# A change to a kernel

A Trainium2 kernel in raw Bass. Each change is traced through the code before it is run; then its result is given, and at the end why.

## The inputs

From the reference program:

~~~python
kernel_name = 'mk_early_fusion_d1_tok_img1024_r4_38bcdd'
~~~

The reference program's inputs, by name, type and shape:

~~~text
x: float32 [64, 3, 84, 84]
txt: float32 [64, 77, 256]
L0_tok_W: float32 [768, 256]
L0_attn_Wq: float32 [256, 256]
L0_attn_Wk: float32 [256, 256]
L0_attn_Wv: float32 [256, 256]
L0_attn_gq: float32 [16]
L0_attn_gk: float32 [16]
L0_attn_Wo: float32 [256, 256]
L0_attn_bo: float32 [256]
L0_attn_ln_w: float32 [256]
L0_attn_ln_b: float32 [256]
L0_ffn_Wg: float32 [256, 8]
L0_ffn_W1: float32 [8, 256, 1024]
L0_ffn_b1: float32 [8, 1024]
L0_ffn_W2: float32 [8, 1024, 256]
L0_ffn_b2: float32 [8, 256]
~~~

## The kernel

This version passes the check below. Parts that the changes do not touch are left out, as marked.

~~~python
from contextlib import ExitStack
import numpy as np
import concourse.bass as bass
from concourse import mybir
F32 = mybir.dt.float32
BF16 = mybir.dt.bfloat16
I32 = mybir.dt.int32
U32 = mybir.dt.uint32
ALU = mybir.AluOpType
ACT = mybir.ActivationFunctionType
AX = mybir.AxisListType
P = 128
B, C_IN, IMG, PATCH = 64, 3, 84, 16
GRID = IMG // PATCH
N_PATCH = GRID * GRID
N_TXT = 77
N = N_PATCH + N_TXT
D = 256
KC = D // P
FLAT = C_IN * PATCH * PATCH
FLATC = FLAT // P
TOKENS = B * N
HEADS, HD = 16, 16
THRESH, SHARP = 0.29514, 15.0
LN_EPS, NORM_EPS = 1e-05, 1e-12
E, F = 8, 1024
FC = F // P
CAP = 2 * 2 * TOKENS // E
PAIR = 2
# ... lines 30 to 35 stand in the diff
GATE_AT, OUT_AT, BIASES = 2 * D, 2 * D + 2 * HEADS, 2 * D + 2 * HEADS + D
WCH = 1024
WCHUNKS = 2 * E * KC
TILE, PARTS = 256, 2
FULL, HALVES = 50, 9
TILES = FULL + HALVES
assert 2 * FULL + HALVES == 2 * TOKENS // P + E - 1 and HALVES >= E
CENTRE = TOKENS
ROWS = 2 * TOKENS
# ... lines 45 to 49 left out
    def __init__(self, eng, sem, per_round=0):
        self.eng, self.sem, self.n, self.base, self.per_round = eng, sem, 0, 0, per_round
    def mark(self, ins):
        self.n += 1
        return ins.then_inc(self.sem, 1)
    def settle(self):
        self.eng.wait_ge(self.sem, self.base + self.n)
    def do(self, ins):
        self.mark(ins)
        self.settle()
# ... lines 60 to 64 left out
    at = steps.n if steps else 0
# ... lines 66 to 72 left out
        steps.base, steps.n = 0, at + steps.per_round * rounds
    for s in range(loop_from + unroll * rounds, total):
        slot(s, s % unroll, known(s))
def wait_before_dma(eng, past, *waits):
    values = [v if isinstance(v, int) else eng.to_reg(v) for _, v in waits]
    eng.wait_ge(*past)
    for (sem, _), value in zip(waits, values):
        eng.wait_ge(sem, value)
def in_turn(steps, *chains):
    left = [(chain, 0) for chain in chains]
    while left:
        going = []
        for chain, last in left:
# ... lines 86 to 89 left out
        left = going
# ... lines 91 to 94 left out
        yield steps.mark(nc.vector.scalar_tensor_tensor(out=t, in0=t, scalar=-0.5, in1=x, op0=ALU.mult, op1=ALU.mult))
        last = nc.vector.scalar_tensor_tensor(out=y, in0=t, scalar=1.5, in1=y, op0=ALU.add, op1=ALU.mult)
        yield steps.mark(last) if n < NEWTON_ROUNDS - 1 else last.then_inc(done, 1)
def prepare_and_tokenise(nc, m, dram):
    DEPTH, LOADS = 4, -(-B * N_PATCH // P)
    width = lambda c: min(P, B * N_PATCH - P * c)
    with ExitStack() as ctx:
        sb = lambda n, s, d: ctx.enter_context(nc.sbuf_tensor(n, s, d))
        sem = lambda n: ctx.enter_context(nc.semaphore(n))
# ... lines 104 to 117 left out
        bias = sb("bias", [P, E * D // P], F32)
# ... lines 119 to 125 left out
        ps_tok = [ctx.enter_context(nc.psum_tensor(f"ps_tok{i}", [P, 512], F32)) for i in range(2)]
        ps_bias = ctx.enter_context(nc.psum_tensor("ps_bias", [P, 512], F32))
# ... lines 128 to 224 left out
        def _(dve):
# ... lines 226 to 281 left out
            for c in range(1, LOADS):
# ... lines 283 to 294 left out
                    copy_constants()
                if c == 10:
# ... lines 297 to 372 stand in the diff
        pb = lambda n: ctx.enter_context(nc.psum_tensor(n, [P, 512], F32))
        h = sb("h", [P, 2, PAIR, D], F32)
# ... lines 375 to 378 left out
        inv = sb("inv", [P, 2, NCOLS], F32)
        inv_t = sb("inv_t", [P, NCOLS], F32)
# ... lines 381 to 386 stand in the diff
        odd_qT = sb("odd_qT", [P, PAIR, KC, N], F32)
        ln_scale = sb("ln_scale", [P, PAIR], F32)
        ln_undo = sb("ln_undo", [P, RING, PAIR], F32)
        x2_shift = sb("x2_shift", [P, PAIR], F32)
# ... lines 391 to 397 left out
        h2 = sb("h2", [P, 2, PAIR, D], F32)
        x2T = sb("x2T", [P, PAIR, KC, N], F32)
        w_stage = sb("w_stage", [P, 2, WCH], F32)
        logits = sb("logits", [P, GB, E], F32)
        mask1 = sb("mask1", [P, GB, E], F32)
        mask2 = sb("mask2", [P, GB, E], F32)
        ex = sb("ex", [P, GB, E], F32)
        sg = sb("sg", [P, 2, GB, E], F32)
        top = sb("top", [P, GB, 8], F32)
# ... lines 407 to 413 stand in the diff
        bT, bQK0, bQK1, bV, bKT, bC = [pb(n) for n in ("bT", "bQK0", "bQK1", "bV", "bKT", "bC")]
        bS = ctx.enter_context(nc.psum_tensor("bS", [P, 2, 512], F32))
        bQK = [bQK0, bQK1]
        xT_ps = bT[:, 0:PAIR * KC * N].rearrange("p (b k n) -> p b k n", b=PAIR, k=KC)
# ... lines 418 to 429 stand in the diff
        out_stored = [sem(f"out_stored{i}") for i in range(2)]
        block = ctx.enter_context(nc.Block())
        late = lambda x, n: x >= n
        def known(s):
            return lambda lag, count: 0 <= s - lag < count
# ... lines 435 to 440 stand in the diff
        def txt_of(s):
            v = dram["txt"].rearrange("(g b) n d -> g n b d", b=PAIR)
            return v[bass.ds(s, 1)].rearrange("o n b d -> (o n) b d")
        def rows_of(t, s):
            v = t[0:TOKENS, :].rearrange("(g b n) d -> g n b d", b=PAIR, n=N)
            return v[bass.ds(s, 1)].rearrange("o n b d -> (o n) b d")
        @block.sync
        def _(sp):
# ... lines 449 to 453 left out
            def slot(s, k, ok):
                o = s - OUT
                if ok(0, SLOTS):
                    if late(s, 2):
                        sp.wait_ge(q["w_hi_ready"], s - 1)
                        sp.wait_ge(q["w_lo_ready"], s - 1)
                    sp.dma_start(w_stage[:, s % 2], dram["w_ffn"][bass.ds(s, 1)].rearrange("o p c -> p (o c)")).then_inc(w_loaded[s % 2], 16)
                if ok(OUT, SLOTS):
                    sp.wait_ge(q["h2_ready"], o + 1)
                    sp.dma_start(rows_of(dram["out"], o), h2[0:N, o % 2]).then_inc(out_stored[o % 2], 16)
                if ok(OUT - 1, SLOTS):
# ... lines 465 to 471 stand in the diff
            run(sp, slot)
# ... lines 473 to 478 stand in the diff
                for b in range(PAIR):
                    for kc in range(KC):
                        mm = nc.tensor.transpose(xT_ps[:, b, kc, :], src[0:N, b, kc * P:(kc + 1) * P], m.ident_f[0:N, 0:N])
                mm.then_inc(done, 1)
            def product(out, at, b, hi, lo, cols, first=True):
                parts = [(x, w, kc) for kc in range(KC) for x, w in ((0, hi), (1, hi), (0, lo))]
                for i, (x, w, kc) in enumerate(parts):
                    mm = nc.tensor.matmul(out, x1T[:, at, b, x, kc, :], w[:, kc, cols], start=first and i == 0, stop=i == len(parts) - 1,
                                          skip_group_check=not first)
                return mm
            def exact(out, lhsT, b, w, cols, first=True):
# ... lines 490 to 504 stand in the diff
                def turn(b):
                    n = 2 * a + b
                    pe.wait_ge(q["qn_ready"], n + 1)
                    if late(n, 1):
                        pe.wait_ge(q["qkT_ready"], n)
                    for c in range(2 * KC):
                        mm = nc.tensor.transpose(qkT_ps[:, c, :], qn[0:N, b, c * P:(c + 1) * P], m.ident_f[0:N, 0:N])
                    mm.then_inc(q["qkT_done"], 1)
# ... lines 513 to 526 left out
                def collapse(pair, b):
# ... lines 528 to 538 left out
                    for c in range(KC):
                        for odd in range(2):
                            for j in range(4):
                                mm = nc.tensor.matmul(bC[32 * j:32 * j + 32, c * N:(c + 1) * N], v_pad[0:N, b, 4 * c + j, odd:odd + 2, :].rearrange("n x d -> n (x d)"),
                                                      sig[0:N, b, j // 2, j % 2, 2 * c + odd, :], start=odd == 0, stop=odd == 1, skip_group_check=True)
                    mm.then_inc(q["col_done"], 1)
                def project_qk(b):
                    if b == 0:
                        pe.wait_ge(q["x1T_hi"], p + 1)
# ... lines 548 to 555 stand in the diff
                    n = 2 * p + b
                    if late(n, 1):
# ... lines 558 to 561 left out
                    nc.tensor.matmul(bV[0:N, D:D + 2 * HEADS], m.ones[:, 0:N], m.bias_rows[:, GATE_AT:OUT_AT], start=False, stop=True,
                                     skip_group_check=True).then_inc(q["v_done"], 1)
# ... lines 564 to 567 left out
                if ok(1, SLOTS):
                    pe.wait_ge(q["x1_ready"], s)
                    if ok(ROUTE + 1, SLOTS):
                        pe.wait_ge(q["lg_read"], r)
# ... lines 572 to 581 stand in the diff
                        pe.wait_ge(q["h2_ready"], o)
                    nc.tensor.matmul(bV[0:N, :], m.ones[:, 0:N], m.bias_rows[:, OUT_AT:BIASES].unsqueeze(1).to_broadcast([P, PAIR, D]), start=True, stop=False,
                                     skip_group_check=True)
                    pe.wait_ge(q["c_ready"], 2 * o + 2)
                    for b in range(PAIR):
                        mm = exact(bV[0:N, b * D:(b + 1) * D], cT, b, m.w_out, slice(0, D), first=False)
                    mm.then_inc(q["wo_done"], 1)
# ... lines 589 to 596 left out
                if has_r:
                    pe.wait_ge(q["x2_ready"], r + 1)
# ... lines 599 to 605 stand in the diff
                    scores(a, 1, 1)
                if has_r:
                    pe.wait_ge(q["x2T_ready"], r + 1)
                    for b in range(PAIR):
                        mm = exact(lg_ps[0:N, b * E:(b + 1) * E], x2T, b, m.w_gate, slice(0, E))
                    mm.then_inc(q["lg_done"], 1)
# ... lines 612 to 617 left out
        def _(act):
            def slot(s, k, ok):
# ... lines 620 to 648 left out
                def squares_of(b):
# ... lines 650 to 653 left out
                    nc.scalar.activation(qk_sq[0:N, b], bQK[b][0:N, :], ACT.Square).then_inc(q["sq_ready"], 1)
                def keep_x2(b):
# ... lines 656 to 665 stand in the diff
                if has_o:
                    keep_gates(o, 1)
# ... lines 668 to 671 left out
                if ok(1, SLOTS):
                    act.wait_ge(q["x1T_done"], s)
# ... lines 674 to 692 left out
                if ok(ROUTE, SLOTS):
                    r = s - ROUTE
                    act.wait_ge(q["x2T_done"], r + 1)
# ... lines 696 to 698 left out
                if has_p:
                    keep_v(0)
                if has_a:
# ... lines 702 to 711 stand in the diff
        def _(pool):
# ... lines 713 to 736 stand in the diff
            v = nc.vector
            dve.wait_ge(q["pad_zero"], 1)
# ... lines 739 to 793 stand in the diff
                now, was = inv[0:N, k % 2], inv[0:N, (k + 1) % 2]
                def normalise(b):
                    if late(p, 1):
                        dve.wait_ge(q["qkT_done"], 2 * p + b - 1)
                    v.tensor_tensor(qn[0:N, b].rearrange("n (h d) -> n h d", d=HD), bQK[b][0:N, :].rearrange("n (h d) -> n h d", d=HD),
                                    now[:, NQK + b * 2 * HEADS:NQK + (b + 1) * 2 * HEADS].unsqueeze(2).to_broadcast([N, 2 * HEADS, HD]),
                                    ALU.mult).then_inc(q["qn_ready"], 1)
# ... lines 801 to 823 left out
                if has_a:
                    st.settle()
                    v.tensor_copy(gate_q[0:N], gate[0:N, :, 0:HEADS].unsqueeze(3).to_broadcast([N, PAIR, HEADS, HD])).then_inc(q["gate_q_ready"], 1)
                    v.tensor_tensor(gate[0:N, :, HEADS:], gate[0:N, :, HEADS:], ln_undo[0:N, a % RING].unsqueeze(2).to_broadcast([N, PAIR, HEADS]),
                                    ALU.mult).then_inc(q["gate_ready"], 1)
# ... lines 829 to 831 left out
                    for b in range(PAIR):
                        ins = v.tensor_tensor(
                            v_pad[0:N, b, :, 0:3:2, :], vg[0:N, b, 0:D].rearrange("n (j u d) -> n j u d", u=2, d=HD),
                            gate[0:N, b, HEADS:].rearrange("n (j u) -> n j u", u=2).unsqueeze(3).to_broadcast([N, HALF, 2, HD]), ALU.mult)
                    ins.then_inc(q["vgate_ready"], 1)
                if ok(1, SLOTS):
# ... lines 838 to 845 stand in the diff
                if has_o:
                    dve.wait_ge(q["wo_done"], o + 1)
                    dve.wait_ge(q["h_again_loaded"], 32 * (o + 1))
# ... lines 849 to 875 left out
                if has_p:
                    sum_squares(1)
                    st.settle()
                    st.mark(v.tensor_scalar(squares[0:N, NQK:NV2], squares[0:N, NQK:NV2], NORM_EPS * NORM_EPS, None, ALU.max))
# ... lines 880 to 890 stand in the diff
                in_turn(st, *chains)
                if ok(0, SLOTS) or has_p or has_o:
                    dve.wait_ge(q["inv_ready"], s + 1)
                if has_o:
                    if late(o, 1):
                        dve.wait_ge(q["x2_ready"], o)
                    v.scalar_tensor_tensor(out=x2_shift[0:N], in0=mv[0:N, 1, :, 0], scalar=-1.0, in1=now[:, NV2:NV1],
                                           op0=ALU.mult, op1=ALU.mult).then_inc(q["x2_shift_ready"], 1)
                if ok(0, SLOTS):
                    st.mark(v.tensor_tensor(ln_undo[0:N, s % RING], now[:, NR2:NCOLS], squares[0:N, NR2:NCOLS], ALU.mult))
                    st.mark(v.tensor_tensor(ln_scale[0:N], now[:, NV1:NR2], now[:, NR2:NCOLS], ALU.mult))
# ... lines 902 to 909 stand in the diff
                if ok(0, SLOTS):
                    st.settle()
                    if late(s, 1):
                        dve.wait_ge(q["x1T_done"], s)
                    for b in range(PAIR):
                        ins = v.tensor_scalar(x1[0:N, b], h[0:N, s % 2, b], mv[0:N, 0, b, 0:1], ln_scale[0:N, b:b + 1], ALU.subtract, ALU.mult)
                    ins.then_inc(q["x1_ready"], 1)
# ... lines 917 to 926 stand in the diff
    LOOP_FROM, UNROLL = 4, 2
    with ExitStack() as ctx:
        sb = lambda n, s, d: ctx.enter_context(nc.sbuf_tensor(n, s, d))
# ... lines 930 to 936 stand in the diff
        to_id = sb("to_id", [P, 2, PARTS], U32)
        weight = sb("weight", [P, 2, PARTS], F32)
        x = sb("x", [P, 2, PARTS, D], F32)
# ... lines 940 to 943 left out
        y = sb("y", [P, 2, PARTS, D], F32)
        bX = pb("bX")
        bH = [pb(f"bH{i}") for i in range(FC // 2)]
# ... lines 947 to 955 stand in the diff
        def run(eng, steps, slot):
            slots(eng, steps, slot, LOOP_FROM, UNROLL, (FULL - LOOP_FROM) // UNROLL, TOTAL)
# ... lines 958 to 961 left out
        def info(eng, which, t, top):
            return eng.value_load(m.tile_info[0:1, which, bass.ds(t, 1)], min_val=0, max_val=top)
        def uses(s, k, each):
            return (s - k % 2) * (each // 2) + each
        def gathers(s, k):
            if isinstance(s, int):
                return 16 * sum(row_parts(t) for t in range(s % 2, s + 1, 2))
            return uses(s, k, 16 * PARTS)
        @block.sync
        def _(sp):
# ... lines 972 to 983 stand in the diff
        def _(pool):
            nc.gpsimd.memset(b2_rows[:], 0.0).then_inc(q["b2_zero"], 1)
            def add(d, k, h):
                before = [(q["added"], 16 * (parts_before(d) + h))] if h or late(d, 1) else []
                wait_before_dma(pool, (q["b2_in"], 16), *([] if h else [(q["y_ready"], d + 1)]), *before)
                nc.gpsimd.indirect_dma_start(dram["out"], bass.IndirectOffsetOnAxis(ap=to_id[:, k % 2, h:h + 1], axis=0),
                                             y[:, k % 2, h], None, compute_op=ALU.add).then_inc(q["added"], 16)
# ... lines 991 to 1070 left out
            st = Steps(dve, q["dve_steps4"], FFN_STEPS)
# ... lines 1072 to 1121 left out
    wide = lambda x: np.broadcast_to(np.asarray(x).reshape(1, -1), (P, np.size(x)))
# ... lines 1123 to 1134 left out
        "tile_no": wide(np.arange(TILES)),
# ... lines 1136 to 1138 left out
class Kept:
    def __init__(self, nc, ctx):
        sb = lambda n, s, d: ctx.enter_context(nc.sbuf_tensor(n, s, d))
# ... lines 1142 to 1148 left out
        self.b1 = sb("b1", [P, E * FC], F32)
        self.tri = sb("tri", [P, P], BF16)
# ... lines 1151 to 1156 stand in the diff
        at = {}
        col = 0
        for name, width in CONSTS.items():
            at[name] = self.consts[:, col:col + width]
            col += width
        self.ident_f, self.tri_f, self.rev_e, self.index_e = at["ident_f"], at["tri_f"], at["rev_e"], at["index_e"]
        self.sign, self.centre, self.centre_e = at["sign"], at["centre"], at["centre_e"]
        self.first_tokens, self.pos_p, self.away = at["first_tokens"], at["pos_p"], at["away"]
        self.below, self.tile_no, self.odd = at["below"], at["tile_no"], at["odd"]
def build(nc, dram):
    dram = dict(dram)
    dram["tok"] = nc.dram_tensor("tok_rows", [B * N_PATCH, D], F32, kind="Internal").ap()
    dram["bias_parts"] = nc.dram_tensor("bias_part_rows", [3, E * D], BF16, kind="Internal").ap()
    dram["xln"] = nc.dram_tensor("xln_rows", [TOKENS, D], F32, kind="Internal").ap()
    dram["table"] = nc.dram_tensor("table_rows", [E * ROWS, 2], F32, kind="Internal").ap()
# ... lines 1172 to 1183 left out
    rows = lambda w: w.reshape(KC, P, -1).transpose(1, 0, 2)
    w1 = a["L0_ffn_W1"].reshape(E * KC, P, F)
    w2 = a["L0_ffn_W2"].reshape(E * 2, 4, P, D).transpose(0, 2, 1, 3).reshape(E * 2, P, 4 * D)
# ... lines 1187 to 1206 left out
    dram = {k[3:]: nc.dram_tensor(k, v.shape, mybir.dt.from_np(v.dtype), kind="ExternalInput").ap() for k, v in arrays.items()}
# ... lines 1208 to 1211 left out
~~~

## The check

Each version is built for the chip and then run in the instruction-level simulator with its race detector on. The run must end, and the outputs must be finite and agree with the reference within bounds. A version can fail by a data race, a semaphore race, a deadlock, NaN or inf, wrong values, a read of memory that it has not written, or a refusal by the build. The simulator fills memory that was never written with NaN and refuses most reads of bytes that still belong to an earlier tile.

## Change 1, to the kernel above

~~~diff
--- before.py
+++ after.py
@@ -30,6 +30,8 @@
 SLOTS = B // PAIR
 GROUP = 4
 GB = GROUP * PAIR
+SIZES = [GROUP] * 6 + [2, 2, 2, 1, 1]
+assert sum(SIZES) == SLOTS
 BIAS_PARTS = 3
 HALF = HEADS // 2
 QKV = 2 * D + D + 2 * HEADS
@@ -297,76 +299,98 @@
                     project_biases()
             split_bias_rows()
             st.settle()
-def plan_tiles(nc, m, st, small, large):
+def plan_tiles(nc, m, st, small, large, planned):
     v = nc.vector
     taken = [0]
     def room(width):
         taken[0] += width
         return small[:, taken[0] - width:taken[0]]
-    first, second, count, halves, full, begin, end, v_start, v_left, rest = [room(E) for _ in range(10)]
-    whole_i = room(E).bitcast(I32)
-    before = room(E * E).rearrange("p (a b) -> p a b", a=E)
+    first, second, count, halves, full, shift_in, rest = [room(E) for _ in range(7)]
+    whole_i, pairs_i = [room(E).bitcast(I32) for _ in range(2)]
+    before = [room(E * E).rearrange("p (a b) -> p a b", a=E) for _ in range(2)]
+    begin, end, v_start, v_left = [[room(E) for _ in range(2)] for _ in range(4)]
     any_, expert, start, left, rows = [room(TILES) for _ in range(5)]
-    own, other = [large[:, i * TILES * E:(i + 1) * TILES * E].rearrange("p (t e) -> p t e", e=E) for i in range(2)]
+    work = [[large[i][:, 0:FULL * E] for i in range(4)], [room(HALVES * E) for _ in range(4)]]
     n1, n2 = m.placed[:, 0:E], m.placed[:, E:2 * E]
-    def share(x, shift):
-        st.do(v.tensor_scalar(whole_i, x, float((1 << shift) - 1), None, ALU.add) if shift == HALF_BITS else v.tensor_copy(whole_i, x))
-        st.do(v.tensor_scalar(whole_i, whole_i, shift, None, ALU.arith_shift_right))
-    def queue(counts):
-        st.do(v.tensor_tensor(before, m.below.rearrange("p (a b) -> p a b", a=E), counts.unsqueeze(1).to_broadcast([P, E, E]), ALU.mult))
-        st.do(v.tensor_reduce(begin, before, AX.X, ALU.add))
-        st.do(v.tensor_tensor(end, begin, counts, ALU.add))
-    def assign(tiles, size):
+    def queue(i, counts):
+        yield st.mark(v.tensor_tensor(before[i], m.below.rearrange("p (a b) -> p a b", a=E), counts.unsqueeze(1).to_broadcast([P, E, E]), ALU.mult))
+        yield st.mark(v.tensor_reduce(begin[i], before[i], AX.X, ALU.add))
+        yield st.mark(v.tensor_tensor(end[i], begin[i], counts, ALU.add))
+    def assign(i, tiles, size, from_start, from_left):
         n = tiles.stop - tiles.start
         t_of = m.tile_no[:, 0:n].unsqueeze(2).to_broadcast([P, n, E])
         over = lambda ap: ap.unsqueeze(1).to_broadcast([P, n, E])
-        mine, work = own[:, tiles], other[:, tiles]
-        st.do(v.tensor_tensor(mine, t_of, over(begin), ALU.is_ge))
-        st.do(v.tensor_tensor(work, t_of, over(end), ALU.is_ge))
-        st.do(v.tensor_tensor(mine, mine, work, ALU.subtract))
-        st.do(v.scalar_tensor_tensor(out=v_start, in0=begin, scalar=float(-size), in1=v_start, op0=ALU.mult, op1=ALU.add))
-        st.do(v.scalar_tensor_tensor(out=v_left, in0=begin, scalar=float(size), in1=v_left, op0=ALU.mult, op1=ALU.add))
-        st.do(v.tensor_reduce(any_[:, tiles], mine, AX.X, ALU.add))
-        for value, out in ((m.index_e, expert), (v_start, start), (v_left, left)):
-            st.do(v.tensor_tensor(work, mine, over(value), ALU.mult))
-            st.do(v.tensor_reduce(out[:, tiles], work, AX.X, ALU.add))
-        st.do(v.tensor_tensor(rows[:, tiles], m.tile_no[:, 0:n], any_[:, tiles], ALU.mult))
-        st.do(v.tensor_scalar(rows[:, tiles], rows[:, tiles], float(size), None, ALU.mult))
-    HALF_BITS = P.bit_length() - 1
-    st.do(v.tensor_scalar(first, n1, float(CAP), None, ALU.min))
-    st.do(v.tensor_scalar(second, n1, -1.0, float(CAP), ALU.mult, ALU.add))
-    st.do(v.tensor_tensor(second, second, n2, ALU.min))
-    st.do(v.tensor_scalar(second, second, 0.0, None, ALU.max))
-    st.do(v.tensor_tensor(count, first, second, ALU.add))
-    share(count, HALF_BITS)
-    st.do(v.tensor_copy(halves, whole_i))
-    share(halves, 1)
-    st.do(v.tensor_copy(full, whole_i))
-    queue(full)
-    st.do(v.tensor_scalar(begin, begin, float(FULL), None, ALU.min))
-    st.do(v.tensor_scalar(end, end, float(FULL), None, ALU.min))
-    st.do(v.tensor_tensor(full, end, begin, ALU.subtract))
-    st.do(v.tensor_tensor(v_start, m.centre_e, first, ALU.subtract))
-    st.do(v.tensor_copy(v_left, count))
-    assign(slice(0, FULL), TILE)
-    st.do(v.scalar_tensor_tensor(out=halves, in0=full, scalar=-2.0, in1=halves, op0=ALU.mult, op1=ALU.add))
-    queue(halves)
-    st.do(v.tensor_scalar(rest, full, float(TILE), None, ALU.mult))
-    st.do(v.tensor_tensor(v_start, m.centre_e, first, ALU.subtract))
-    st.do(v.tensor_tensor(v_start, v_start, rest, ALU.add))
-    st.do(v.tensor_tensor(v_left, count, rest, ALU.subtract))
-    assign(slice(FULL, TILES), P)
-    st.do(v.tensor_tensor(start, start, rows, ALU.add))
-    st.do(v.tensor_tensor(left, left, rows, ALU.subtract))
-    for h in range(PARTS):
-        st.do(v.tensor_tensor(m.valid[:, :, h], left, m.pos_p[:, h:h + 1].to_broadcast([P, TILES]), ALU.is_gt))
-    st.do(v.tensor_copy(m.tile_info[:, 0, :], expert))
-    st.do(v.tensor_copy(m.tile_info[:, 1, :], start))
+        mine, w1, w2, w3 = [w.rearrange("p (t e) -> p t e", e=E) for w in work[i]]
+        st.mark(v.scalar_tensor_tensor(out=v_start[i], in0=begin[i], scalar=float(-size), in1=from_start, op0=ALU.mult, op1=ALU.add))
+        st.mark(v.scalar_tensor_tensor(out=v_left[i], in0=begin[i], scalar=float(size), in1=from_left, op0=ALU.mult, op1=ALU.add))
+        st.mark(v.tensor_tensor(mine, t_of, over(begin[i]), ALU.is_ge))
+        yield st.mark(v.tensor_tensor(w1, t_of, over(end[i]), ALU.is_ge))
+        yield st.mark(v.tensor_tensor(mine, mine, w1, ALU.subtract))
+        st.mark(v.tensor_reduce(any_[:, tiles], mine, AX.X, ALU.add))
+        st.mark(v.tensor_tensor(w2, mine, over(v_start[i]), ALU.mult))
+        st.mark(v.tensor_tensor(w3, mine, over(v_left[i]), ALU.mult))
+        yield st.mark(v.tensor_tensor(w1, mine, over(m.index_e), ALU.mult))
+        st.mark(v.scalar_tensor_tensor(out=rows[:, tiles], in0=m.tile_no[:, 0:n], scalar=float(size), in1=any_[:, tiles], op0=ALU.mult, op1=ALU.mult))
+        st.mark(v.tensor_reduce(start[:, tiles], w2, AX.X, ALU.add))
+        st.mark(v.tensor_reduce(left[:, tiles], w3, AX.X, ALU.add))
+        yield st.mark(v.tensor_reduce(expert[:, tiles], w1, AX.X, ALU.add))
+        st.mark(v.tensor_tensor(start[:, tiles], start[:, tiles], rows[:, tiles], ALU.add))
+        yield st.mark(v.tensor_tensor(left[:, tiles], left[:, tiles], rows[:, tiles], ALU.subtract))
+        st.mark(v.tensor_copy(m.tile_info[:, 0, tiles], expert[:, tiles]))
+        v.tensor_copy(m.tile_info[:, 1, tiles], start[:, tiles]).then_inc(planned, 1)
+        for h in range(PARTS):
+            ins = st.mark(v.tensor_tensor(m.valid[:, tiles, h], left[:, tiles], m.pos_p[:, h:h + 1].to_broadcast([P, n]), ALU.is_gt))
+        yield ins
+    def full_tiles():
+        yield from assign(0, slice(0, FULL), TILE, shift_in, count)
+    def half_tiles():
+        yield st.mark(v.tensor_tensor(full, end[0], begin[0], ALU.subtract))
+        st.mark(v.tensor_scalar(rest, full, float(TILE), None, ALU.mult))
+        yield st.mark(v.scalar_tensor_tensor(out=halves, in0=full, scalar=-2.0, in1=halves, op0=ALU.mult, op1=ALU.add))
+        st.mark(v.tensor_tensor(first, shift_in, rest, ALU.add))
+        st.mark(v.tensor_tensor(second, count, rest, ALU.subtract))
+        yield from queue(1, halves)
+        yield from assign(1, slice(FULL, TILES), P, first, second)
+    half_bits = P.bit_length() - 1
+    yield True
+    st.mark(v.tensor_scalar(first, n1, float(CAP), None, ALU.min))
+    yield st.mark(v.tensor_scalar(second, n1, -1.0, float(CAP), ALU.mult, ALU.add))
+    st.mark(v.tensor_tensor(shift_in, m.centre_e, first, ALU.subtract))
+    yield st.mark(v.scalar_tensor_tensor(out=second, in0=second, scalar=0.0, in1=n2, op0=ALU.max, op1=ALU.min))
+    yield st.mark(v.tensor_tensor(count, first, second, ALU.add))
+    yield st.mark(v.tensor_scalar(whole_i, count, float(P - 1), None, ALU.add))
+    yield st.mark(v.tensor_scalar(whole_i, whole_i, half_bits, None, ALU.arith_shift_right))
+    st.mark(v.tensor_copy(halves, whole_i))
+    yield st.mark(v.tensor_scalar(pairs_i, whole_i, 1, None, ALU.arith_shift_right))
+    yield st.mark(v.tensor_copy(full, pairs_i))
+    yield from queue(0, full)
+    st.mark(v.tensor_scalar(begin[0], begin[0], float(FULL), None, ALU.min))
+    yield st.mark(v.tensor_scalar(end[0], end[0], float(FULL), None, ALU.min))
+    left_over = [(full_tiles(), steps_now(st)), (half_tiles(), steps_now(st))]
+    while left_over:
+        going = []
+        for chain, last in left_over:
+            st.eng.wait_ge(st.sem, st.base + last)
+            if next(chain, None) is not None:
+                going.append((chain, st.n))
+        left_over = going
+        yield True
+def steps_now(st):
+    return st.n
 def fusion_attention(nc, m, dram):
-    PROJ, ATT, OUT, ROUTE, PLACE = 2, 3, 4, 5, 10
-    TOTAL = SLOTS + PLACE
+    PROJ, ATT, OUT, ROUTE = 2, 3, 4, 5
     RING = GROUP
-    CHOOSE_AT, PLACE_AT = (PLACE - 1) % RING, PLACE % RING
+    groups = [(sum(SIZES[:i]), n) for i, n in enumerate(SIZES)]
+    choose_in = {first + n + ROUTE: (first, n) for first, n in groups}
+    place_in = {first + n + ROUTE + 1: (first, n) for first, n in groups}
+    TOTAL = max(place_in) + 1
+    LAST = SLOTS - 1
+    scatter_in = {s: [] for s in range(TOTAL)}
+    for placed_in, (first, n) in place_in.items():
+        per_slot = 1 if n == GROUP and first + n < SLOTS - 2 * GROUP else 2
+        for c in range(first, first + n):
+            scatter_in[placed_in + (c - first) // per_slot].append((c, first + n))
+    cols_of = lambda first, n: slice(PAIR * (first % GROUP), PAIR * (first % GROUP + n))
     with ExitStack() as ctx:
         sb = lambda n, s, d: ctx.enter_context(nc.sbuf_tensor(n, s, d))
         sem = lambda n: ctx.enter_context(nc.semaphore(n))
@@ -381,6 +405,7 @@
         x1 = sb("x1", [P, PAIR, D], F32)
         x2 = sb("x2", [P, PAIR, D], F32)
         qk_sq = sb("qk_sq", [P, PAIR, 2 * D], F32)
+        qk4 = qk_sq.rearrange("p g (b c) -> p g b c", b=PAIR)
         x1T = sb("x1T", [P, 2, PAIR, 2, KC, N], BF16)
         qn = sb("qn", [P, PAIR, 2 * D], F32)
         qkT = sb("qkT", [P, PAIR, 2 * KC, N], F32)
@@ -407,7 +432,7 @@
         masks = sb("masks", [P, GB, 2, E], BF16)
         places = sb("places", [P, GB, 2, E], F32)
         entry = sb("entry", [P, GB, 2, 2], F32)
-        slot_f = sb("slot_f", [P, GB, 2], F32)
+        slot_f = top[:, :, 4:6]
         slot_i = sb("slot_i", [P, GB, 2], U32)
         sums = sb("sums", [P, 2 * E], F32)
         sig_bias = sb("sig_bias", [P, 1], F32)
@@ -418,12 +443,12 @@
         qkT_ps = bKT[:, 0:2 * KC * N].rearrange("p (c n) -> p c n", c=2 * KC)
         lg_ps = bT[:, 4 * N:4 * N + PAIR * E]
         W = 2 * E
-        rank_ps, count_ps = bQK1[:, 0:GB * W], bQK1[:, GB * W:(GB + 1) * W]
+        rank_ps, count_ps = lambda n: bQK1[:, 0:PAIR * n * W], lambda n: bQK1[:, GB * W:(GB + 1) * W]
         names = """x1_ready x1T_done x1T_hi x1T_lo qk_done v_done v_copied sq_ready inv_ready
             qn_ready qkT_done qkT_ready score_done sig_ready gate_ready gate_q_ready x2_shift_ready vgate_ready
             col_done cg_ready c_ready wo_done h2_ready x2_ready xln_stored x2T_done x2T_ready lg_done
             lg_read masks_ready pos_done pos_read entry_ready scattered w_hi_ready w_lo_ready dve_steps2
-            pad_zero bias_set ex_ready sg_ready h_again_loaded""".split()
+            pad_zero bias_set ex_ready sg_ready h_again_loaded planned""".split()
         q = {n: sem(n) for n in names}
         h_loaded = [sem(f"h_loaded{i}") for i in range(2)]
         w_loaded = [sem(f"w_loaded{i}") for i in range(2)]
@@ -435,6 +460,8 @@
         def run(eng, slot):
             for s in range(TOTAL):
                 slot(s, s % RING, known(s))
+        def rows_of_x2(g):
+            return x1 if g == LAST else x2
         def tok_of(s):
             v = dram["tok"].rearrange("(g b n) d -> g n b d", b=PAIR, n=N_PATCH)
             return v[bass.ds(s, 1)].rearrange("o n b d -> (o n) b d")
@@ -465,7 +492,7 @@
                     load(h_again, o + 1, q["h_again_loaded"])
                 if ok(OUT + 1, SLOTS):
                     sp.wait_ge(q["x2_ready"], o)
-                    sp.dma_start(rows_of(dram["xln"], o - 1), x2[0:N]).then_inc(q["xln_stored"], 16)
+                    sp.dma_start(rows_of(dram["xln"], o - 1), rows_of_x2(o - 1)[0:N]).then_inc(q["xln_stored"], 16)
                 if ok(-2, SLOTS):
                     sp.wait_ge(q["x1_ready"], s + 1)
                     load(h[:, s % 2], s + 2, h_loaded[s % 2])
@@ -473,6 +500,11 @@
             for i in range(2):
                 sp.wait_ge(out_stored[i], 16 * SLOTS // 2)
             sp.wait_ge(q["xln_stored"], 16 * SLOTS)
+            sp.wait_ge(q["planned"], 2)
+            starts = [first_row(sp, m, t, P * PARTS) for t in range(2)]
+            sp.wait_ge(q["scattered"], 64 * SLOTS)
+            for t, start in enumerate(starts):
+                load_tab(sp, m, dram, start, t, PARTS)
         @block.tensor
         def _(pe):
             def transposes(src, done):
@@ -490,15 +522,16 @@
                 for kc in range(KC):
                     mm = nc.tensor.matmul(out, lhsT[:, b, kc, :], w[:, kc, cols], start=first and kc == 0, stop=kc == KC - 1, skip_group_check=not first)
                 return mm
-            def ranks():
-                mk = masks[0:N].rearrange("n b c e -> n (b c e)")
-                add = lambda out, lhs, rhs, first, last: nc.tensor.matmul(out, lhs, rhs, start=first, stop=last, skip_group_check=True)
-                add(rank_ps, m.tri[0:N, :], mk, True, False)
-                for back in range(1, GB):
-                    add(rank_ps[:, back * W:], m.ones[0:N, :], mk[:, 0:(GB - back) * W], False, back == GB - 1)
-                for b in range(GB):
-                    mm = add(count_ps, m.ones[0:N, :], mk[:, b * W:(b + 1) * W], b == 0, b == GB - 1)
-                mm.then_inc(q["pos_done"], GROUP)
+            def ranks(first, n):
+                nb = PAIR * n
+                mk = masks[0:N, cols_of(first, n)].rearrange("n b c e -> n (b c e)")
+                add = lambda out, lhs, rhs, start, stop: nc.tensor.matmul(out, lhs, rhs, start=start, stop=stop, skip_group_check=True)
+                add(rank_ps(n), m.tri[0:N, :], mk, True, False)
+                for back in range(1, nb):
+                    add(rank_ps(n)[:, back * W:], m.ones[0:N, :], mk[:, 0:(nb - back) * W], False, back == nb - 1)
+                for b in range(nb):
+                    mm = add(count_ps(n), m.ones[0:N, :], mk[:, b * W:(b + 1) * W], b == 0, b == nb - 1)
+                mm.then_inc(q["pos_done"], n)
             def slot(s, k, ok):
                 p, a, o, r = s - PROJ, s - ATT, s - OUT, s - ROUTE
                 has_p, has_a, has_o, has_r = ok(PROJ, SLOTS), ok(ATT, SLOTS), ok(OUT, SLOTS), ok(ROUTE, SLOTS)
@@ -548,8 +581,8 @@
                         pe.wait_ge(q["x1T_lo"], p + 1)
                     if late(p, 1):
                         pe.wait_ge(q["qn_ready"], 2 * p + b - 1)
-                    if b == 1 and k == PLACE_AT and ok(PLACE, SLOTS):
-                        pe.wait_ge(q["pos_read"], s - 1 - ROUTE)
+                    if b == 1 and s in place_in:
+                        pe.wait_ge(q["pos_read"], sum(place_in[s]))
                     nc.tensor.matmul(bQK[b][0:N, :], m.ones[:, 0:N], m.bias_rows[:, 0:GATE_AT], start=True, stop=False, skip_group_check=True)
                     product(bQK[b][0:N, :], p % 2, b, m.w_hi, m.w_lo, slice(0, 2 * D), first=False).then_inc(q["qk_done"], 1)
                 def project_v(b):
@@ -572,10 +605,13 @@
                     transposes(x1, q["x1T_done"])
                 if has_a:
                     scores(a, 0, 0)
-                if k == PLACE_AT and ok(PLACE, SLOTS):
-                    pe.wait_ge(q["masks_ready"], s - 1 - ROUTE)
+                if s in place_in:
+                    first, n = place_in[s]
+                    pe.wait_ge(q["masks_ready"], first + n)
                     pe.wait_ge(q["qn_ready"], 2 * min(p, SLOTS))
-                    ranks()
+                    if not has_p:
+                        pe.wait_ge(q["pos_read"], first)
+                    ranks(first, n)
                 if has_o:
                     pe.wait_ge(q["v_copied"], 2 * min(p, SLOTS))
                     if late(o, 1) and not has_p:
@@ -599,7 +635,7 @@
                     pe.wait_ge(q["x1T_lo"], min(s, SLOTS))
                     if late(r, 1):
                         pe.wait_ge(q["lg_read"], r)
-                    transposes(x2, q["x2T_done"])
+                    transposes(rows_of_x2(r), q["x2T_done"])
                 if has_p:
                     project_v(0)
                 if has_a:
@@ -656,10 +692,12 @@
                     n = o - 1
                     if b == 0:
                         act.wait_ge(q["x2_shift_ready"], n + 1)
-                        if late(n, 1):
+                        if n == LAST:
+                            act.wait_ge(q["x1T_done"], SLOTS)
+                        elif late(n, 1):
                             act.wait_ge(q["xln_stored"], 16 * n)
                             act.wait_ge(q["x2T_done"], n)
-                    ins = nc.scalar.activation(x2[0:N, b], h2[0:N, n % 2, b], ACT.Identity, bias=x2_shift[0:N, b:b + 1],
+                    ins = nc.scalar.activation(rows_of_x2(n)[0:N, b], h2[0:N, n % 2, b], ACT.Identity, bias=x2_shift[0:N, b:b + 1],
                                                scale=inv[0:N, (k + 1) % 2, NV2 + b:NV2 + b + 1])
                     if b == PAIR - 1:
                         ins.then_inc(q["x2_ready"], 1)
@@ -702,10 +740,12 @@
                     resonance(a, 1, 1)
                 if has_p:
                     keep_v(1)
-                if k == CHOOSE_AT and ok(PLACE - 1, SLOTS):
-                    act.wait_ge(q["ex_ready"], s - ROUTE)
-                    nc.scalar.activation(sg[0:N, 0], ex[0:N], ACT.Sigmoid)
-                    nc.scalar.activation(sg[0:N, 1], ex[0:N], ACT.Sigmoid, scale=-1.0).then_inc(q["sg_ready"], GROUP)
+                if s in choose_in:
+                    first, n = choose_in[s]
+                    cols = cols_of(first, n)
+                    act.wait_ge(q["ex_ready"], first + n)
+                    nc.scalar.activation(sg[0:N, 0, cols], ex[0:N, cols], ACT.Sigmoid)
+                    nc.scalar.activation(sg[0:N, 1, cols], ex[0:N, cols], ACT.Sigmoid, scale=-1.0).then_inc(q["sg_ready"], n)
             act.wait_ge(q["bias_set"], 1)
             run(act, slot)
         @block.gpsimd
@@ -713,24 +753,14 @@
             nc.gpsimd.memset(sig_bias[:], -THRESH * SHARP).then_inc(q["bias_set"], 1)
             nc.gpsimd.memset(v_pad[:], 0.0).then_inc(q["pad_zero"], 1)
             pool.wait_ge(q["pad_zero"], 1)
-            def scatter(c, k, ok, b):
-                if ok(PLACE, SLOTS):
-                    first = (k - PLACE) % RING
-                    wait_before_dma(pool, (q["pad_zero"], 1), (q["entry_ready"], c + (GROUP - first)))
-                    for i in range(2):
-                        nc.gpsimd.indirect_dma_start(dram["table"], bass.IndirectOffsetOnAxis(ap=slot_i[0:N, PAIR * first + b, i:i + 1], axis=0),
-                                                     entry[0:N, PAIR * first + b, i, :], None).then_inc(q["scattered"], 16)
             def slot(s, k, ok):
-                c = s - PLACE
-                if k != PLACE_AT:
-                    scatter(c, k, ok, 0)
-                if k != PLACE_AT:
-                    scatter(c, k, ok, 1)
-                if k == PLACE_AT:
-                    scatter(c, k, ok, 0)
-                    scatter(c, k, ok, 1)
+                for c, done in scatter_in[s]:
+                    wait_before_dma(pool, (q["pad_zero"], 1), (q["entry_ready"], done))
+                    for b in range(PAIR * (c % GROUP), PAIR * (c % GROUP + 1)):
+                        for i in range(2):
+                            nc.gpsimd.indirect_dma_start(dram["table"], bass.IndirectOffsetOnAxis(ap=slot_i[0:N, b, i:i + 1], axis=0),
+                                                         entry[0:N, b, i, :], None).then_inc(q["scattered"], 16)
             run(pool, slot)
-            pool.wait_ge(q["scattered"], 16 * 4 * SLOTS)
         @block.vector
         def _(dve):
             st = Steps(dve, q["dve_steps2"])
@@ -739,55 +769,61 @@
             st.mark(v.memset(squares[:], 1.0))
             st.mark(v.memset(inv[:], 1.0))
             st.settle()
-            wide = lambda ap: ap.to_broadcast([N, GB, E])
-            col = lambda i: top[0:N, :, i:i + 1]
-            def choose(x, mask, best):
-                iota = m.rev_e[0:N].unsqueeze(1).to_broadcast([N, GB, E])
+            def choose(x, mask, best, cols):
+                nb = cols.stop - cols.start
+                col = lambda i: top[0:N, cols, i:i + 1]
+                wide = lambda ap: ap.to_broadcast([N, nb, E])
+                iota = m.rev_e[0:N].unsqueeze(1).to_broadcast([N, nb, E])
                 yield st.mark(v.tensor_reduce(col(best), x, AX.X, ALU.max))
                 yield st.mark(v.tensor_tensor(mask, x, wide(col(best)), ALU.is_equal))
                 yield st.mark(v.tensor_tensor(mask, mask, iota, ALU.mult))
                 yield st.mark(v.tensor_reduce(col(2), mask, AX.X, ALU.max))
                 yield st.mark(v.tensor_tensor(mask, mask, wide(col(2)), ALU.is_equal))
-            def route():
-                L, M1, M2, X = logits[0:N], mask1[0:N], mask2[0:N], ex[0:N]
-                yield from choose(L, M1, 0)
+            def route(first, n):
+                cols = cols_of(first, n)
+                best = top[0:N, cols, 0:1].to_broadcast([N, PAIR * n, E])
+                L, M1, M2, X = logits[0:N, cols], mask1[0:N, cols], mask2[0:N, cols], ex[0:N, cols]
+                yield from choose(L, M1, 0, cols)
                 yield st.mark(v.scalar_tensor_tensor(out=X, in0=M1, scalar=-3.0e38, in1=L, op0=ALU.mult, op1=ALU.add))
-                yield from choose(X, M2, 1)
-                st.mark(v.tensor_copy(masks[0:N, :, 0, :], M1))
-                v.tensor_copy(masks[0:N, :, 1, :], M2).then_inc(q["masks_ready"], GROUP)
-                yield v.tensor_tensor(X, L, wide(col(0)), ALU.subtract).then_inc(q["ex_ready"], GROUP)
-            def read_ranks(done):
-                dve.wait_ge(q["pos_done"], done)
-                st.mark(v.tensor_copy(sums[:], count_ps))
-                v.tensor_tensor(places[0:N].rearrange("n b c e -> n b (c e)"), rank_ps[0:N, :].rearrange("n (b w) -> n b w", w=W),
-                                m.placed[0:N].unsqueeze(1).to_broadcast([N, GB, W]), ALU.add).then_inc(q["pos_read"], GROUP)
-            def place(s):
-                done = s - 1 - ROUTE
-                both = lambda ap: ap.rearrange("p (c e) -> p c e", c=2).unsqueeze(1).to_broadcast([N, GB, 2, E])
-                M2, EX = mask2[0:N], ex[0:N]
-                dve.wait_ge(q["sg_ready"], done)
-                st.mark(v.reciprocal(EX, sg[0:N, 1]))
-                dve.wait_ge(q["pos_read"], done)
+                yield from choose(X, M2, 1, cols)
+                st.mark(v.tensor_copy(masks[0:N, cols, 0, :], M1))
+                v.tensor_copy(masks[0:N, cols, 1, :], M2).then_inc(q["masks_ready"], n)
+                yield v.tensor_tensor(X, L, best, ALU.subtract).then_inc(q["ex_ready"], n)
+            def read_ranks(first, n):
+                nb = PAIR * n
+                dve.wait_ge(q["pos_done"], first + n)
+                st.mark(v.tensor_copy(sums[:], count_ps(n)))
+                v.tensor_tensor(places[0:N, cols_of(first, n)].rearrange("n b c e -> n b (c e)"), rank_ps(n)[0:N, :].rearrange("n (b w) -> n b w", w=W),
+                                m.placed[0:N].unsqueeze(1).to_broadcast([N, nb, W]), ALU.add).then_inc(q["pos_read"], n)
+            def place(first, n):
+                nb = PAIR * n
+                cols = cols_of(first, n)
+                col = lambda i: top[0:N, cols, i:i + 1]
+                both = lambda ap: ap.rearrange("p (c e) -> p c e", c=2).unsqueeze(1).to_broadcast([N, nb, 2, E])
+                M2, EX, PL, ids = mask2[0:N, cols], ex[0:N, cols], places[0:N, cols], m.token_id[0:N, cols]
+                dve.wait_ge(q["pos_read"], first + n)
                 st.mark(v.tensor_tensor(m.placed[:], m.placed[:], sums[:], ALU.add))
-                yield st.mark(v.tensor_tensor(places[0:N], places[0:N], both(m.sign[0:N]), ALU.mult))
-                st.mark(v.tensor_tensor(EX, EX, sg[0:N, 0], ALU.mult))
-                yield st.mark(v.tensor_tensor(places[0:N], places[0:N], both(m.centre[0:N]), ALU.add))
+                yield st.mark(v.tensor_tensor(PL, PL, both(m.sign[0:N]), ALU.mult))
+                dve.wait_ge(q["sg_ready"], first + n)
+                st.mark(v.reciprocal(EX, sg[0:N, 1, cols]))
+                yield st.mark(v.tensor_tensor(PL, PL, both(m.centre[0:N]), ALU.add))
+                st.mark(v.tensor_tensor(EX, EX, sg[0:N, 0, cols], ALU.mult))
+                yield st.mark(v.tensor_tensor(PL, PL, masks[0:N, cols], ALU.mult))
                 st.mark(v.tensor_reduce(col(2), EX, AX.X, ALU.add))
-                yield st.mark(v.tensor_tensor(places[0:N], places[0:N], masks[0:N], ALU.mult))
                 st.mark(v.tensor_tensor(EX, EX, M2, ALU.mult))
-                if late(s, PLACE + GROUP):
-                    dve.wait_ge(q["scattered"], 64 * (s - PLACE))
-                yield st.mark(v.tensor_reduce(slot_f[0:N], places[0:N], AX.X, ALU.add))
+                if first + n > GROUP:
+                    dve.wait_ge(q["scattered"], 64 * (first + n - GROUP))
+                yield st.mark(v.tensor_reduce(slot_f[0:N, cols], PL, AX.X, ALU.add))
                 st.mark(v.tensor_reduce(col(3), EX, AX.X, ALU.add))
                 st.mark(v.reciprocal(col(2), col(2)))
-                yield st.mark(v.tensor_copy(slot_i[0:N], slot_f[0:N]))
+                yield st.mark(v.tensor_copy(slot_i[0:N, cols], slot_f[0:N, cols]))
                 st.mark(v.tensor_scalar(col(6), col(2), 1e-9, None, ALU.add))
                 st.mark(v.tensor_tensor(col(3), col(3), col(2), ALU.mult))
-                yield st.mark(v.tensor_copy(entry[0:N, :, :, 0], m.token_id[0:N].unsqueeze(2).to_broadcast([N, GB, 2])))
+                yield st.mark(v.tensor_copy(entry[0:N, cols, :, 0], ids.unsqueeze(2).to_broadcast([N, nb, 2])))
                 yield st.mark(v.tensor_tensor(col(6), col(6), col(3), ALU.add))
-                st.mark(v.tensor_scalar(m.token_id[0:N], m.token_id[0:N], float(GB * N), None, ALU.add))
+                st.mark(v.tensor_scalar(ids, ids, float(GB * N), None, ALU.add))
                 yield st.mark(v.reciprocal(col(6), col(6)))
-                yield v.tensor_tensor(entry[0:N, :, :, 1], top[0:N, :, 2:4], col(6).to_broadcast([N, GB, 2]), ALU.mult).then_inc(q["entry_ready"], GROUP)
+                yield v.tensor_tensor(entry[0:N, cols, :, 1], top[0:N, cols, 2:4], col(6).to_broadcast([N, nb, 2]), ALU.mult).then_inc(q["entry_ready"], n)
             def slot(s, k, ok):
                 p, a, o, r = s - PROJ, s - ATT, s - OUT, s - ROUTE
                 has_p, has_a, has_o, has_r = ok(PROJ, SLOTS), ok(ATT, SLOTS), ok(OUT, SLOTS), ok(ROUTE, SLOTS)
@@ -838,8 +874,8 @@
                     dve.wait_ge(q["w_hi_ready"], s)
                     v.tensor_tensor(m.w_ffn_lo[:, bass.ds(s - 1, 1)].rearrange("p o c -> p (o c)"), w_stage[:, (s - 1) % 2],
                                     m.w_ffn_hi[:, bass.ds(s - 1, 1)].rearrange("p o c -> p (o c)"), ALU.subtract).then_inc(q["w_lo_ready"], 1)
-                if k == PLACE_AT and ok(PLACE, SLOTS):
-                    read_ranks(s - 1 - ROUTE)
+                if s in place_in:
+                    read_ranks(*place_in[s])
                 if ok(1, SLOTS):
                     dve.wait_ge(q["x1T_hi"], s)
                     v.tensor_tensor(x1T[:, (s - 1) % 2, :, 1], xT_ps, x1T[:, (s - 1) % 2, :, 0], ALU.subtract).then_inc(q["x1T_lo"], 1)
@@ -880,11 +916,15 @@
                 chains = []
                 if ok(0, SLOTS) or has_p or has_o:
                     chains.append(inverse_sqrt(nc, st, q["inv_ready"], now, squares[0:N], inv_t[0:N]))
-                if k == CHOOSE_AT and ok(PLACE - 1, SLOTS):
-                    dve.wait_ge(q["lg_read"], s - ROUTE)
-                    chains.append(route())
-                if k == PLACE_AT and ok(PLACE, SLOTS):
-                    chains.append(place(s))
+                if s in choose_in:
+                    dve.wait_ge(q["lg_read"], sum(choose_in[s]))
+                    chains.append(route(*choose_in[s]))
+                if s in place_in:
+                    chains.append(place(*place_in[s]))
+                if s == TOTAL - 1:
+                    dve.wait_ge(q["qkT_done"], 2 * SLOTS)
+                    chains.append(plan_tiles(nc, m, st, qn[:].rearrange("p b c -> p (b c)"),
+                                             [t[:, g].rearrange("p b c -> p (b c)") for t in (qk4, h) for g in range(2)], q["planned"]))
                 if has_a:
                     chains.append(first_context())
                 st.settle()
@@ -902,8 +942,8 @@
                 if has_p:
                     normalise(0)
                 if has_r:
-                    if k == CHOOSE_AT and ok(PLACE - 1, SLOTS):
-                        dve.wait_ge(q["ex_ready"], s - ROUTE)
+                    if s in choose_in:
+                        dve.wait_ge(q["ex_ready"], sum(choose_in[s]))
                     dve.wait_ge(q["lg_done"], r + 1)
                     at = slice(PAIR * ((k - ROUTE) % RING), PAIR * ((k - ROUTE) % RING + 1))
                     v.tensor_copy(logits[0:N, at], lg_ps[0:N, :].rearrange("n (b e) -> n b e", e=E)).then_inc(q["lg_read"], 1)
@@ -917,10 +957,11 @@
                 if has_p:
                     normalise(1)
             run(dve, slot)
-            dve.wait_ge(q["qkT_done"], 2 * SLOTS)
             st.settle()
-            plan_tiles(nc, m, st, qn[:].rearrange("p b c -> p (b c)"), qk_sq[:].rearrange("p b c -> p (b c)"))
-            st.settle()
+def first_row(eng, m, t, rows):
+    return eng.value_load(m.tile_info[0:1, 1, bass.ds(t, 1)], min_val=0, max_val=E * ROWS - rows)
+def load_tab(eng, m, dram, start, at, n):
+    eng.dma_start(m.tab[:, at, 0:n], dram["table"][bass.ds(start, P * n), :].rearrange("(h p) c -> p h c", p=P)).then_inc(m.tab_in[at], 16)
 def expert_tiles(nc, m, dram):
     UP, DOWN = 1, 2
     TOTAL = TILES + DOWN
@@ -930,7 +971,6 @@
         sem = lambda n: ctx.enter_context(nc.semaphore(n))
         pb = lambda n: ctx.enter_context(nc.psum_tensor(n, [P, 512], F32))
         b2_rows = sb("b2_rows", [P, E, D], BF16)
-        tab = sb("tab", [P, 2, PARTS, 2], F32)
         away = sb("away", [P, PARTS, 2], F32)
         kept = sb("kept", [P, 2, PARTS, 2], F32)
         from_id = sb("from_id", [P, 2, PARTS], U32)
@@ -947,9 +987,9 @@
         bY = [pb(f"bY{i}") for i in range(2)]
         x_ps = bX[:, :].rearrange("p (c n) -> p c n", c=KC)
         names = """b2_in b2_zero ids_ready weight_ready gathered0 gathered1 turned xT_hi xT_lo up_done gelu_ready act_ready
-            down_done y_ready added dve_steps4 tab_in0 tab_in1""".split()
+            down_done y_ready added dve_steps4""".split()
         q = {n: sem(n) for n in names}
-        tab_in = [q["tab_in0"], q["tab_in1"]]
+        tab, tab_in = m.tab, m.tab_in
         gathered = [q["gathered0"], q["gathered1"]]
         block = ctx.enter_context(nc.Block())
         late = lambda v, n: not isinstance(v, int) or v >= n
@@ -972,12 +1012,10 @@
             sp.wait_ge(q["b2_zero"], 1)
             sp.dma_start(b2_rows[0:BIAS_PARTS].rearrange("p e d -> p (e d)"), dram["bias_parts"]).then_inc(q["b2_in"], 16)
             def slot(s, k, ok):
-                if ok(0, TILES):
-                    if late(s, 2):
-                        sp.wait_ge(q["ids_ready"], s - 1)
+                if ok(0, TILES) and late(s, 2):
+                    sp.wait_ge(q["ids_ready"], s - 1)
                     n = row_parts(s)
-                    start = info(sp, 1, s, E * ROWS - P * n)
-                    sp.dma_start(tab[:, k % 2, 0:n], dram["table"][bass.ds(start, P * n), :].rearrange("(h p) c -> p h c", p=P)).then_inc(tab_in[k % 2], 16)
+                    load_tab(sp, m, dram, first_row(sp, m, s, P * n), k % 2, n)
             run(sp, None, slot)
             sp.wait_ge(q["added"], 16 * parts_before(TILES))
         @block.gpsimd
@@ -1151,6 +1189,8 @@
         self.ones = sb("ones", [P, P], BF16)
         self.token_id = sb("token_id", [P, GB], F32)
         self.placed = sb("placed", [P, 2 * E], F32)
+        self.tab = sb("tab", [P, 2, PARTS, 2], F32)
+        self.tab_in = [ctx.enter_context(nc.semaphore(f"tab_in{i}")) for i in range(2)]
         self.valid = sb("valid", [P, TILES, PARTS], F32)
         self.tile_info = sb("tile_info", [P, 2, TILES], I32)
         self.consts = sb("consts", [P, sum(CONSTS.values())], F32)
~~~

### Trace

1. The diff, in order.
   - SIZES: six groups of 4, then 2, 2, 2, 1, 1.
   - plan_tiles becomes a generator with two interleaved chains. Its scratch is qn plus halves of qk_sq and h.
   - fusion_attention gets choose_in, place_in and scatter_in. TOTAL shrinks.
   - slot_f moves into top[:, :, 4:6]. rank_ps and count_ps become functions.
   - The last x2 goes into x1 (ACT writer, PE reader, SP store).
   - SP waits `planned` and `scattered`, then loads the first two tabs. tab and tab_in move to Kept.
   - PE ranks, ACT sigmoids, Pool scatters and DVE route/read_ranks/place take (first, n) and column slices.
   - plan_tiles joins the chains of the last slot. The expert phase skips tab loads for s < 2.

2. Schedule. Groups: (0,4), (4,4), (8,4), (12,4), (16,4), (20,4), (24,2), (26,2), (28,2), (30,1), (31,1); the sum is 32. choose_in: 9, 13, 17, 21, 25, 29, 31, 33, 35, 36, 37. place_in: 10, 14, 18, 22, 26, 30, 32, 34, 36, 37, 38. TOTAL = 39. For scatter_in, groups up to (16,4) put one c per slot (26..29 for the last). (20,4) fails `first + n < 24`, so c = 20, 21 go in slot 30 and c = 22, 23 in slot 31. Every index is below 39.

3. Does the logits write collide with a route chain? Slot 31: route reads cols 0:4 and r = 26 writes 4:6. Slot 33: route reads 4:8 and r = 28 writes 0:2. Slot 36: route reads 4:6 and r = 31 writes 6:8. Lg_read is waited at `sum(choose_in[s])`, and ex_ready precedes the write. No overlap.

4. Slots 36 and 37 run route and place together. Slot 36: place(28,2) holds cols 0:4, route(30,1) holds 4:6. Slot 37: place uses 4:6, route uses 6:8. ex, masks, mask2 and top are sliced by cols, and slot_f at top indices 4, 5 avoids indices 0, 1, 2, 3, 6. Disjoint.

5. PSUM bank bQK1. At s = 32, p = 30: ranks wait qn_ready 60, and project_qk(1) waits pos_read 26, which read_ranks(24,2) gives. At s = 34, p = 32, so has_p is false and `pe.wait_ge(q["pos_read"], first)` waits 26, given in slot 32. Slots 36, 37, 38 wait 28, 30, 31. count_ps starts at column 128 and rank_ps(1) uses columns 0:32. Rank groups are complete before the count's start=True clears bits. Closed.

6. x1 as the last x2. keep_x2 with n = 31 runs at s = 36 and waits x1T_done 32. That is the last transposition of x1 at s = 32, after its writer raised x1_ready. The store at s = 36 has o - 1 = 31 and takes x1, and the transposition has r = 31 and also takes x1. Stores 30 and 31 may now be in flight together on xln_stored, but the only later wait is the full 16 * 32. ACT's earlier wait for n = 30 precedes x2_ready 32, so store 31 cannot feed it.

7. plan_tiles operands. room: 56 + 16 + 128 + 64 + 295 + 288 = 847 of 1024 columns. large: 400 of 512 columns in each of four parts. qn is free after qkT_done 64. For qk_sq and h, place waits pos_done 32 in read_ranks and sg_ready 32 before plan's large writes, so PE and ACT are past their older work; h's last load was consumed by x1 at s = 31. m.placed: plan's first `yield True` follows place's first turn, which marked the add into placed. The omitted in_turn body decides whether plan's recorded count includes it; the visible twin loop appends st.n after next(), which would. Inside the chains, shift_in, count, begin[0] and end[0] are not overwritten after the split; half_tiles overwrites first, second and full only after their uses.

8. Tab prefetch. SP waits planned 2 (both info copies), reads the starts, then waits scattered 64 * 32 = 2048, which is every scatter: 4 DMAs of 16 for each of 32 c. tab and tab_in live in Kept, and the expert slot skips exactly s = 0, 1. Nothing remains open there.

9. token_id. A column advances by GB * N each time its group is placed; c and c + 4 differ by 8N. Correct for partial groups too.

10. Which increments meet the wait on `scattered` in place? The line is `dve.wait_ge(q["scattered"], 64 * (first + n - GROUP))`. It guards the overwrite of slot_i and entry, which scatter DMAs read. Full groups first. Slot 14, (4,4): wait 64 * 4 = 256. Pool has issued only c = 0..3, because c = 4 waits `entry_ready` 8, which comes at the end of this same place. The threshold equals all that was issued, so it is exact. Slot 30, (20,4): wait 64 * 20 = 1280, issued c = 0..19. Exact.

11. Slot 32, (24,2): wait 64 * 22 = 1408. Columns 0:4 were last used by c = 20, 21. Pool's gate for c = 20..23 is entry_ready 24, reached at the end of place in slot 30. Nothing else holds Pool: its slot body waits only pad_zero and entry_ready. So c = 22, 23 can be issued right behind 20, 21, and up to 24 * 64 = 1536 increments are outstanding or done when the wait looks for 1408.

12. Can the 128 increments of c = 22, 23 stand in for those of c = 20, 21? The Trainium skill's DMA page says that a DMA runs on up to 16 engines that finish independently, that two DMAs in flight on one semaphore can let a wait pass before the earlier one has landed, and that sharing a queue does not order completion. Increments from c = 22 and 23 on faster engines can fill the count while part of c = 20 or 21 is unfinished. The threshold needs 22 of 24 issued groups, and no line ties it to the first 22. The tail is all like this: slot 34 waits 24 with up to 26 issued, slot 36 waits 26 with 28, slot 37 waits 27 with 30, slot 38 waits 28 with 31.

13. Does another wait order the scatters of c = 20, 21 before the DVE write? SP's full wait comes after its slots, and pos_read, sg_ready and pos_done come from compute engines. wait_before_dma in the scatter names no `scattered`. The printed code otherwise separates overlapping transfers by parity semaphores (h_loaded, w_loaded, out_stored, gathered0 and gathered1), the last for gathers. So the suspicion stands.

14. Weighing. Data flow, columns, scratch and the prefetch hold. The partial wait on `scattered`, first at slot 32, can be met by different increments, and it guards slot_i and entry, which in-flight DMAs may still read. The likeliest report is a semaphore race; a data race on entry or slot_i is the second form of the same fault. If the simulator treats Pool's DMAs as completing in issue order, the version would pass, with this wait as its riskiest point.

Verdict before the run: it fails with a semaphore race (chance of passing: 30 in 100).

### Result

The version failed with a data race.

~~~text
RaceCondition: Single-core race (core 0)
WRITE(ex) without proper synchronization with prior op READ(ex) which is DVE instruction #477, but this WRITE is only synchronized with DVE instructions through #475.
Prior Instruction I-9061 : DVE TensorReduce wait:S[dve_steps2]>=292 out=[dt.float32@top_set+2:[[64, 102], [8, 8]]] in=[dt.float32@ex_set:[[64, 102], [8, 8], [1, 8]]] op=AluOpType.add axis=AxisListType.X  update:S[dve_steps2]++1
Current Instruction I-9062 : DVE TensorTensor out=[dt.float32@ex_set:[[64, 102], [1, 64]]] in=[dt.float32@ex_set:[[64, 102], [1, 64]], dt.float32@mask2_set:[[64, 102], [1, 64]]] op=AluOpType.mult  update:S[dve_steps2]++1
~~~

## Trying a fix

The message names two neighbours in `place`: the `TensorReduce` (#477) reads `ex` into `col(2)`, and the `TensorTensor` multiplies `ex` by `mask2` in place. The wait for 292 belongs to the reduce; the multiply has none and is synchronised only through #475. Before the change, `yield st.mark` on the `places` product stood between them; the change moved that product ahead of the reduce, so both share one turn. The repair can be a counted wait between read and overwrite: a `yield` on the reduce supplies it, without moving operands. The other turns of `place` and `plan_tiles` show no such pair. Steps 11 and 12 found a separate fault: from slot 32, increments outside the wait on `scattered` are ordered neither after it nor after those it counts. Only `first` column groups can have been issued then, so `64 * first` counts them all.

~~~diff
--- before.py
+++ after.py
@@ -810,8 +810,8 @@
                 st.mark(v.tensor_tensor(EX, EX, sg[0:N, 0, cols], ALU.mult))
                 yield st.mark(v.tensor_tensor(PL, PL, masks[0:N, cols], ALU.mult))
-                st.mark(v.tensor_reduce(col(2), EX, AX.X, ALU.add))
+                yield st.mark(v.tensor_reduce(col(2), EX, AX.X, ALU.add))
                 st.mark(v.tensor_tensor(EX, EX, M2, ALU.mult))
                 if first + n > GROUP:
-                    dve.wait_ge(q["scattered"], 64 * (first + n - GROUP))
+                    dve.wait_ge(q["scattered"], 64 * first)
                 yield st.mark(v.tensor_reduce(slot_f[0:N, cols], PL, AX.X, ALU.add))
                 st.mark(v.tensor_reduce(col(3), EX, AX.X, ALU.add))
~~~

The added turn makes the multiply wait for the reduce, and later turns keep their order. The wait on `scattered` stays equal for full groups and becomes exact in the tail. It cannot deadlock: Pool needs only `entry_ready` up to `first`, raised by earlier places. No storage is added. The remaining risk is a later fault in the tail slots or in `plan_tiles`, partly resting on left-out lines, that the early stop hid. Chance of passing: 77 in 100.

The patched version passed the check.

The run confirms that the patched version passes in the simulator; it was not run on a chip. The `yield` cures the race on `ex`. That a resumed chain waits for its own last mark rests on lines of `in_turn` that are left out; the passing run bears it out. No run tested the `scattered` hunk alone, so it and the fault behind it are not proven. With that hunk slot 32 waits for 1536 increments in place of 1408, those of c = 22 and 23 included, though its columns need only c = 20 and 21.

## Why change 1 failed

The deciding rule comes from the message: in this check, when one DVE instruction writes bytes that an earlier DVE instruction reads, a wait or an explicit drain is needed between them. Before the change, resuming after the yielded `places` product supplied the wait. Between two instructions, the Trainium skill's VectorE page measures stale data for a read after a write, and its TensorE page calls the VectorE queue strict FIFO. Harm from this write after read on a chip is therefore unclear (not run).

The trace in hindsight. Step 4 visited `place` but compared only column slices between chains and the indices of `top`: "ex, masks, mask2 and top are sliced by cols". No step walked the instructions inside one turn of `place`. Step 14's "Data flow, columns, scratch and the prefetch hold" assumed that their order was sound.

Step 14 also said that the version would pass if Pool's DMAs completed in issue order. It would still fail on this pair. The semaphore race it called likeliest, and its second form, a data race on `entry` or `slot_i`, were not what the run reported.

Steps 10 to 12 count correctly and describe a second fault that no run reported: the first run stopped on `ex`, and the patched version changed both places at once. By the rule for counted waits it is a fault unless the increments of c = 22 and 23 are ordered after those of c = 20 and 21, and sharing Pool's queue does not order them across engines. The patched version's `64 * first` counts every scatter that can have been issued, so it does not rest on that order.

Step 13 overstates the parity separation, since step 6 itself has two stores in flight on `xln_stored`.

To carry over. When instructions in a yield-separated DVE chain are reordered, list for each turn between two yields every buffer read and written, and look for two instructions that touch the same bytes, at least one of them writing, with no counted wait between them.
